# Re-staggering the second-half attention pipeline (scores, max, exp, transpose, values, output turn-back) across the LSTM steps

A Trainium2 kernel in raw Bass, reviewed for correctness before it was run.

## The reference

~~~python
import numpy as np
import jax
import jax.numpy as jnp
def _softmax(x, axis=-1):
    return jax.nn.softmax(x, axis=axis)
def _gelu(x):
    return jax.nn.gelu(x, approximate=True)
def _silu(x):
    return jax.nn.silu(x)
def _sigmoid(x):
    return jax.nn.sigmoid(x)
def _layernorm(x, axis=-1, eps=1e-05):
    m = jnp.mean(x, axis=axis, keepdims=True)
    v = jnp.var(x, axis=axis, keepdims=True)
    return (x - m) / jnp.sqrt(v + eps)
def _scatter_add(tgt, idx, src, axis=0):
    return tgt.at[idx].add(src)
def _segment_sum(src, seg, n):
    return jax.ops.segment_sum(src, seg, n)
kernel_name = 'mk_adaln_attn_ffn_d1_seqx_r8_1b65b6'
def setup_inputs(seed: int=0):
    np.random.seed(seed)
    _w = jnp.asarray
    def _rec_inputs():
        import jax
        import jax.numpy as jnp
        _rk = jax.random.key(seed)
        x = -5.13e-06 + 0.01765 * jax.random.normal(jax.random.fold_in(_rk, 1), (4, 256, 128), jnp.float32)
        _lenS = 256 - jax.random.randint(jax.random.fold_in(_rk, 7), (4,), 0, max(1, 256 // 4) + 1, jnp.int32)
        _lenS2 = 256 - jax.random.randint(jax.random.fold_in(_rk, 8), (4,), 0, max(1, 256 // 4) + 1, jnp.int32)
        cond_1024 = 0.0061147 + 1.02565 * jax.random.normal(jax.random.fold_in(_rk, 11), (4, 128), jnp.float32)
        return (x, cond_1024)
    x, cond_1024 = _rec_inputs()
    def _L0_cond_setup():
        import math
        import jax, jax.numpy as jnp
        import numpy as np
        EPS = 1e-07
        MAX_TANH_ARG = 1.0 - 1e-05
        def _norm(x):
            return jnp.sqrt(jnp.sum(x * x, axis=-1, keepdims=True)).clip(EPS)
        def logmap0(x):
            n = _norm(x)
            return jnp.arctanh(jnp.clip(n, EPS, MAX_TANH_ARG)) * x / n
        def expmap0(v):
            n = _norm(v)
            return jnp.tanh(n) * v / n
        def mobius_add(x, y):
            x2 = jnp.sum(x * x, -1, keepdims=True)
            y2 = jnp.sum(y * y, -1, keepdims=True)
            xy = jnp.sum(x * y, -1, keepdims=True)
            num = (1 + 2 * xy + y2) * x + (1 - x2) * y
            den = (1 + 2 * xy + x2 * y2).clip(EPS)
            return num / den
        def plin(x, w, b):
            return expmap0(logmap0(x) @ w + b)
        def layer_norm(x, eps=1e-06):
            m = x.mean(-1, keepdims=True)
            v = ((x - m) ** 2).mean(-1, keepdims=True)
            return (x - m) / jnp.sqrt(v + eps)
        def _beta(a, b):
            return math.exp(math.lgamma(a) + math.lgamma(b) - math.lgamma(a + b))
        D, H, FF = (128, 16, 512)
        HD = D // H
        BETA_N = _beta(D / 2, 0.5)
        BETA_H = _beta(HD / 2, 0.5)
        def _to_heads(p):
            B, S, _ = p.shape
            t = logmap0(p).reshape(B, S, H, HD) * (BETA_H / BETA_N)
            return expmap0(jnp.transpose(t, (0, 2, 1, 3)))
        def _from_heads(ph):
            B, _, S, _ = ph.shape
            t = logmap0(ph) * (BETA_N / BETA_H)
            t = jnp.transpose(t, (0, 2, 1, 3)).reshape(B, S, D)
            return expmap0(t)
        key = jax.random.key(seed)
        ks = jax.random.split(key, 20)
        B, S = (4, 128)
        x = expmap0(0.02 * jax.random.normal(ks[0], (B, S, D), jnp.float32))
        t_emb = jax.random.normal(ks[1], (B, 1, D), jnp.float32)
        g = lambda k, sh: 0.02 * jax.random.normal(k, sh, jnp.float32)
        return {'x': x, 't_emb': t_emb, 'w_q': g(ks[2], (D, D)), 'b_q': jnp.zeros((D,), jnp.float32), 'w_k': g(ks[3], (D, D)), 'b_k': jnp.zeros((D,), jnp.float32), 'w_v': g(ks[4], (D, D)), 'b_v': jnp.zeros((D,), jnp.float32), 'w_o': g(ks[5], (D, D)), 'b_o': jnp.zeros((D,), jnp.float32), 'w_f1': g(ks[6], (D, FF)), 'b_f1': jnp.zeros((FF,), jnp.float32), 'w_f2': g(ks[7], (FF, D)), 'b_f2': jnp.zeros((D,), jnp.float32), 'w_ada': g(ks[8], (D, 6 * D)), 'b_ada': jnp.zeros((6 * D,), jnp.float32)}
    _L0_cond_all = _L0_cond_setup()
    _L0_cond_in = {k: v for k, v in _L0_cond_all.items() if k in ('w_q', 'b_q', 'w_k', 'b_k', 'w_v', 'b_v', 'w_o', 'b_o', 'w_f1', 'b_f1', 'w_f2', 'b_f2', 'w_ada', 'b_ada')}
    del _L0_cond_all
    def _L0_attn_setup():
        import math
        import jax, jax.numpy as jnp
        import numpy as np
        D_MODEL = 128
        N_HEADS = 16
        D_K = D_MODEL // N_HEADS
        D_C = 32
        B, S = (2, 256)
        key = jax.random.key(seed)
        ks = jax.random.split(key, 7)
        sd = lambda fan_in: 1.0 / math.sqrt(fan_in)
        return {'x': jax.random.normal(ks[0], (B, S, D_MODEL), dtype=jnp.float32), 'W_dq': jax.random.uniform(ks[1], (D_MODEL, D_C), minval=-sd(D_MODEL), maxval=sd(D_MODEL), dtype=jnp.float32), 'W_uq': jax.random.uniform(ks[2], (D_C, N_HEADS * D_K), minval=-sd(D_C), maxval=sd(D_C), dtype=jnp.float32), 'W_dkv': jax.random.uniform(ks[3], (D_MODEL, D_C), minval=-sd(D_MODEL), maxval=sd(D_MODEL), dtype=jnp.float32), 'W_uk': jax.random.uniform(ks[4], (D_C, N_HEADS * D_K), minval=-sd(D_C), maxval=sd(D_C), dtype=jnp.float32), 'W_uv': jax.random.uniform(ks[5], (D_C, N_HEADS * D_K), minval=-sd(D_C), maxval=sd(D_C), dtype=jnp.float32), 'W_o': jax.random.uniform(ks[6], (N_HEADS * D_K, D_MODEL), minval=-sd(N_HEADS * D_K), maxval=sd(N_HEADS * D_K), dtype=jnp.float32)}
    _L0_attn_all = _L0_attn_setup()
    _L0_attn_in = {k: v for k, v in _L0_attn_all.items() if k in ('W_dq', 'W_uq', 'W_dkv', 'W_uk', 'W_uv', 'W_o')}
    del _L0_attn_all
    def _L0_cond2_setup():
        import jax, jax.numpy as jnp
        import numpy as np
        import math
        N, T, D, H = (64, 64, 128, 128)
        key = jax.random.key(seed)
        k1, k2, k3, k4 = jax.random.split(key, 4)
        x = jax.random.normal(k1, (N, T, D), dtype=jnp.float32)
        h0 = jax.random.normal(k2, (N, H), dtype=jnp.float32)
        Wx = jax.random.normal(k3, (D, 4 * H), dtype=jnp.float32) / math.sqrt(D)
        Wh = jax.random.normal(k4, (H, 4 * H), dtype=jnp.float32) / math.sqrt(H)
        b = jnp.zeros((4 * H,), dtype=jnp.float32)
        return {'x': x, 'h0': h0, 'Wx': Wx, 'Wh': Wh, 'b': b}
    _L0_cond2_all = _L0_cond2_setup()
    _L0_cond2_in = {k: v for k, v in _L0_cond2_all.items() if k in ('Wx', 'Wh', 'b')}
    del _L0_cond2_all
    def _L0_ffn_setup():
        import jax, jax.numpy as jnp
        import numpy as np
        N_EMBD = 128
        N_STATE = 512
        key = jax.random.key(seed)
        k_x, k_w1, k_b1, k_w2, k_b2 = jax.random.split(key, 5)
        x = jax.random.normal(k_x, (4, 256, N_EMBD), dtype=jnp.float32)
        w1 = jax.random.normal(k_w1, (N_EMBD, N_STATE), dtype=jnp.float32) * (1.0 / np.sqrt(N_EMBD))
        b1 = jax.random.normal(k_b1, (N_STATE,), dtype=jnp.float32) * 0.02
        w2 = jax.random.normal(k_w2, (N_STATE, N_EMBD), dtype=jnp.float32) * (1.0 / np.sqrt(N_STATE))
        b2 = jax.random.normal(k_b2, (N_EMBD,), dtype=jnp.float32) * 0.02
        return {'x': x, 'w1': w1, 'b1': b1, 'w2': w2, 'b2': b2}
    _L0_ffn_all = _L0_ffn_setup()
    _L0_ffn_in = {k: v for k, v in _L0_ffn_all.items() if k in ('w1', 'b1', 'w2', 'b2')}
    del _L0_ffn_all
    return {'x': x, 'cond_1024': cond_1024, 'L0_cond_w_q': _L0_cond_in['w_q'], 'L0_cond_b_q': _L0_cond_in['b_q'], 'L0_cond_w_k': _L0_cond_in['w_k'], 'L0_cond_b_k': _L0_cond_in['b_k'], 'L0_cond_w_v': _L0_cond_in['w_v'], 'L0_cond_b_v': _L0_cond_in['b_v'], 'L0_cond_w_o': _L0_cond_in['w_o'], 'L0_cond_b_o': _L0_cond_in['b_o'], 'L0_cond_w_f1': _L0_cond_in['w_f1'], 'L0_cond_b_f1': _L0_cond_in['b_f1'], 'L0_cond_w_f2': _L0_cond_in['w_f2'], 'L0_cond_b_f2': _L0_cond_in['b_f2'], 'L0_cond_w_ada': _L0_cond_in['w_ada'], 'L0_cond_b_ada': _L0_cond_in['b_ada'], 'L0_attn_W_dq': _L0_attn_in['W_dq'], 'L0_attn_W_uq': _L0_attn_in['W_uq'], 'L0_attn_W_dkv': _L0_attn_in['W_dkv'], 'L0_attn_W_uk': _L0_attn_in['W_uk'], 'L0_attn_W_uv': _L0_attn_in['W_uv'], 'L0_attn_W_o': _L0_attn_in['W_o'], 'L0_cond2_Wx': _L0_cond2_in['Wx'], 'L0_cond2_Wh': _L0_cond2_in['Wh'], 'L0_cond2_b': _L0_cond2_in['b'], 'L0_ffn_w1': _L0_ffn_in['w1'], 'L0_ffn_b1': _L0_ffn_in['b1'], 'L0_ffn_w2': _L0_ffn_in['w2'], 'L0_ffn_b2': _L0_ffn_in['b2']}
def reference(x, cond_1024, L0_cond_w_q, L0_cond_b_q, L0_cond_w_k, L0_cond_b_k, L0_cond_w_v, L0_cond_b_v, L0_cond_w_o, L0_cond_b_o, L0_cond_w_f1, L0_cond_b_f1, L0_cond_w_f2, L0_cond_b_f2, L0_cond_w_ada, L0_cond_b_ada, L0_attn_W_dq, L0_attn_W_uq, L0_attn_W_dkv, L0_attn_W_uk, L0_attn_W_uv, L0_attn_W_o, L0_cond2_Wx, L0_cond2_Wh, L0_cond2_b, L0_ffn_w1, L0_ffn_b1, L0_ffn_w2, L0_ffn_b2):
    import jax
    import jax.numpy as jnp
    def _L0_cond_ref(x, t_emb, w_q, b_q, w_k, b_k, w_v, b_v, w_o, b_o, w_f1, b_f1, w_f2, b_f2, w_ada, b_ada):
        import math
        import jax, jax.numpy as jnp
        import numpy as np
        EPS = 1e-07
        MAX_TANH_ARG = 1.0 - 1e-05
        def _norm(x):
            return jnp.sqrt(jnp.sum(x * x, axis=-1, keepdims=True)).clip(EPS)
        def logmap0(x):
            n = _norm(x)
            return jnp.arctanh(jnp.clip(n, EPS, MAX_TANH_ARG)) * x / n
        def expmap0(v):
            n = _norm(v)
            return jnp.tanh(n) * v / n
        def mobius_add(x, y):
            x2 = jnp.sum(x * x, -1, keepdims=True)
            y2 = jnp.sum(y * y, -1, keepdims=True)
            xy = jnp.sum(x * y, -1, keepdims=True)
            num = (1 + 2 * xy + y2) * x + (1 - x2) * y
            den = (1 + 2 * xy + x2 * y2).clip(EPS)
            return num / den
        def plin(x, w, b):
            return expmap0(logmap0(x) @ w + b)
        def layer_norm(x, eps=1e-06):
            m = x.mean(-1, keepdims=True)
            v = ((x - m) ** 2).mean(-1, keepdims=True)
            return (x - m) / jnp.sqrt(v + eps)
        def _beta(a, b):
            return math.exp(math.lgamma(a) + math.lgamma(b) - math.lgamma(a + b))
        D, H, FF = (128, 16, 512)
        HD = D // H
        BETA_N = _beta(D / 2, 0.5)
        BETA_H = _beta(HD / 2, 0.5)
        def _to_heads(p):
            B, S, _ = p.shape
            t = logmap0(p).reshape(B, S, H, HD) * (BETA_H / BETA_N)
            return expmap0(jnp.transpose(t, (0, 2, 1, 3)))
        def _from_heads(ph):
            B, _, S, _ = ph.shape
            t = logmap0(ph) * (BETA_N / BETA_H)
            t = jnp.transpose(t, (0, 2, 1, 3)).reshape(B, S, D)
            return expmap0(t)
        ada = t_emb @ w_ada + b_ada
        sh_msa, sc_msa, g_msa, sh_mlp, sc_mlp, g_mlp = jnp.split(ada, 6, axis=-1)
        residual = x
        xn = layer_norm(logmap0(x))
        xm = expmap0(xn * (1 + sc_msa) + sh_msa)
        q = _to_heads(plin(xm, w_q, b_q))
        k = _to_heads(plin(xm, w_k, b_k))
        v = _to_heads(plin(xm, w_v, b_v))
        qt, kt, vt = (logmap0(q), logmap0(k), logmap0(v))
        scores = jnp.einsum('bhqd,bhkd->bhqk', qt, kt) / math.sqrt(HD)
        attn = jax.nn.softmax(scores, axis=-1)
        out_h = expmap0(jnp.einsum('bhqk,bhkd->bhqd', attn, vt))
        attn_out = plin(_from_heads(out_h), w_o, b_o)
        attn_t = g_msa * logmap0(attn_out)
        x = mobius_add(residual, expmap0(attn_t))
        residual = x
        xn = layer_norm(logmap0(x))
        xm = expmap0(xn * (1 + sc_mlp) + sh_mlp)
        ff = plin(plin(xm, w_f1, b_f1), w_f2, b_f2)
        ff_t = g_mlp * logmap0(ff)
        return mobius_add(residual, expmap0(ff_t))
    def _L0_attn_ref(x, W_dq, W_uq, W_dkv, W_uk, W_uv, W_o):
        import math
        import jax, jax.numpy as jnp
        import numpy as np
        D_MODEL = 128
        N_HEADS = 16
        D_K = D_MODEL // N_HEADS
        D_C = 32
        B, S = (2, 256)
        Bx, Sx, _ = x.shape
        c_q = x @ W_dq
        Q = (c_q @ W_uq).reshape(Bx, Sx, N_HEADS, D_K)
        c_kv = x @ W_dkv
        K = (c_kv @ W_uk).reshape(Bx, Sx, N_HEADS, D_K)
        V = (c_kv @ W_uv).reshape(Bx, Sx, N_HEADS, D_K)
        scores = jnp.einsum('bqhd,bkhd->bhqk', Q, K) / math.sqrt(D_K)
        causal = jnp.tril(jnp.ones((Sx, Sx), dtype=bool))
        scores = jnp.where(causal, scores, -jnp.inf)
        attn = jax.nn.softmax(scores, axis=-1)
        out = jnp.einsum('bhqk,bkhd->bqhd', attn, V).reshape(Bx, Sx, N_HEADS * D_K)
        return out @ W_o
    def _L0_cond2_ref(x, h0, Wx, Wh, b):
        import jax, jax.numpy as jnp
        import numpy as np
        import math
        N, T, D, H = (64, 64, 128, 128)
        Hdim = h0.shape[1]
        xW = jnp.einsum('ntd,dg->ntg', x, Wx) + b
        def step(carry, xw_t):
            prev_h, prev_c = carry
            a = xw_t + prev_h @ Wh
            i = jax.nn.sigmoid(a[:, :Hdim])
            f = jax.nn.sigmoid(a[:, Hdim:2 * Hdim])
            o = jax.nn.sigmoid(a[:, 2 * Hdim:3 * Hdim])
            g = jnp.tanh(a[:, 3 * Hdim:])
            next_c = f * prev_c + i * g
            next_h = o * jnp.tanh(next_c)
            return ((next_h, next_c), next_h)
        c0 = jnp.zeros_like(h0)
        _, hs = jax.lax.scan(step, (h0, c0), jnp.swapaxes(xW, 0, 1))
        return jnp.swapaxes(hs, 0, 1)
    def _L0_ffn_ref(x, w1, b1, w2, b2):
        import jax, jax.numpy as jnp
        import numpy as np
        N_EMBD = 128
        N_STATE = 512
        h = jax.nn.gelu(jnp.einsum('bse,eh->bsh', x, w1) + b1, approximate=False)
        return jnp.einsum('bsh,he->bse', h, w2) + b2
    x = x + _L0_attn_ref(_L0_cond_ref(x, cond_1024[:, None, :], L0_cond_w_q, L0_cond_b_q, L0_cond_w_k, L0_cond_b_k, L0_cond_w_v, L0_cond_b_v, L0_cond_w_o, L0_cond_b_o, L0_cond_w_f1, L0_cond_b_f1, L0_cond_w_f2, L0_cond_b_f2, L0_cond_w_ada, L0_cond_b_ada), L0_attn_W_dq, L0_attn_W_uq, L0_attn_W_dkv, L0_attn_W_uk, L0_attn_W_uv, L0_attn_W_o)
    x = x + _L0_ffn_ref(_L0_cond2_ref(x, cond_1024, L0_cond2_Wx, L0_cond2_Wh, L0_cond2_b), L0_ffn_w1, L0_ffn_b1, L0_ffn_w2, L0_ffn_b2)
    return x
_drawn_inputs = setup_inputs
def setup_inputs(seed=0):
    import zlib
    import numpy as np
    out = dict(_drawn_inputs(seed))
    spreads = {'L0_cond_b_q': (0.0, 2.0),
     'L0_cond_b_k': (0.0, 2.0),
     'L0_cond_b_v': (0.0, 0.312),
     'L0_cond_b_o': (0.0, 0.1),
     'L0_cond_b_f1': (0.0, 0.1),
     'L0_cond_b_f2': (0.0, 0.1),
     'L0_cond_b_ada': (0.0, 0.1),
     'L0_cond2_b': (0.0, 0.1)}
    factors = {'L0_cond_w_q': 43.429,
     'L0_cond_w_k': 8.0,
     'L0_cond_w_v': 6.6,
     'L0_attn_W_dq': 64.0,
     'L0_attn_W_uq': 64.0,
     'L0_attn_W_uk': 64.0}
    for name, (base, spread) in spreads.items():
        noise = np.random.default_rng([zlib.crc32(name.encode()), seed]).standard_normal(out[name].shape)
        drawn = base * np.exp(spread * noise) if base else spread * noise
        out[name] = jnp.asarray(drawn.astype(out[name].dtype))
    for name, factor in factors.items():
        out[name] = (out[name] * factor).astype(out[name].dtype)
    return out
~~~

## The kernel before

This version passed the check below.

Parts that the change does not touch are left out, as marked.

~~~python
import math
from contextlib import ExitStack
import concourse.bass as bass
from concourse import mybir
ALU = mybir.AluOpType
ACT = mybir.ActivationFunctionType
AX = mybir.AxisListType
F32 = mybir.dt.float32
F16 = mybir.dt.float16
BF16 = mybir.dt.bfloat16
B, S, D, H = 4, 256, 128, 16
HD = D // H
FF = 512
P = 128
HALVES = S // P
TILES = B * HALVES
GROUP = 4
NG = H // GROUP
FC = FF // P
VP = 32
LN_EXP = "natural_log_exp_and_others"
TANH_EXP = "exp_and_others"
EPS = 1e-7
MAX_TANH_ARG = 1.0 - 1e-5
CLIP = math.atanh(0.9999899864196777)
LN_EPS = 1e-6
TINY = EPS * EPS
SERIES_TO = 0.25
def _beta(a, b):
    return math.exp(math.lgamma(a) + math.lgamma(b) - math.lgamma(a + b))
HEADS_UP = _beta(HD / 2, 0.5) / _beta(D / 2, 0.5)
SCALE = 1.0 / math.sqrt(HD)
MASKED = -1e30
QK_SCALE = 1024.0
SLOTS = 4
(X_SQ, ARG, IS_SMALL, LN_MINUS, LN_PLUS, N_SQ, ALPHA, V_FACTOR, NORM_SQ, U_NORM,
 XY, TANH_N, Y_FACTOR, Y_SQ, X_WEIGHT, U_WEIGHT, DENOM, F1_FACTOR, ROOT, NEWTON, GUARDED) = range(21)
SMALL_COLS = 21
STEPS = 32
CHUNKS = S // STEPS
H_SCALE = 2.0
ROUNDER = 1.5 * 2.0 ** 13
SMALLEST = 1e-20
W_SCALE = 16.0
A_SCALE = H_SCALE * W_SCALE
BF16_PARTS = 3
BIAS_ROWS = BF16_PARTS * 4
def adaln_attention_lstm_ffn(nc, x, cond, w_q, b_q, w_k, b_k, w_v, b_v, w_o, b_o, w_f1, b_f1, w_f2, b_f2,
                             w_ada, b_ada, W_dq, W_uq, W_dkv, W_uk, W_uv, W_o, Wx, Wh, b_g, w1, b1, w2, b2, out):
    with ExitStack() as ctx:
        def sb(name, shape, dt=F32):
            return ctx.enter_context(nc.sbuf_tensor(name, shape, dt))
        def ps(name, shape, dt=F32):
            return ctx.enter_context(nc.psum_tensor(name, shape, dt))
        def sem(name):
            return ctx.enter_context(nc.semaphore(name))
# ... lines 57 to 214 left out
        ms_mm = sem("ms_mm")
        mx_ready = sem("mx_ready")
        mp_ready = sem("mp_ready")
        mt_mm = sem("mt_mm")
        mt_ready = sem("mt_ready")
        mpv_mm = sem("mpv_mm")
        mo_copied = sem("mo_copied")
        mo_turned = sem("mo_turned")
        mo_normed = sem("mo_normed")
        moT_mm = sem("moT_mm")
        moT_ready = sem("moT_ready")
        bias_part = sem("bias_part")
        bias_ready = sem("bias_ready")
        wo_turned = sem("wo_turned")
        woT_ready = sem("woT_ready")
        wox_mm = sem("wox_mm")
        wox_ready = sem("wox_ready")
        x_turned = sem("x_turned")
        xT_ready = sem("xT_ready")
        w_ready = sem("w_ready")
        h_ready = sem("h_ready")
        hist_ready = sem("hist_ready")
        keep_mm = sem("keep_mm")
        emit_mm = sem("emit_mm")
        new_mm = sem("new_mm")
        keep_act = sem("keep_act")
        emit_act = sem("emit_act")
        new_act = sem("new_act")
        kept = sem("kept")
        c_new = sem("c_new")
        th_act = sem("th_act")
        sig_ready = sem("sig_ready")
        inv_ready = sem("inv_ready")
        ff_mm = sem("ff_mm")
        gel_ready = sem("gel_ready")
        y_mm = sem("y_mm")
        y_ready = sem("y_ready")
        stored = [sem("stored_even"), sem("stored_odd")]
        block = ctx.enter_context(nc.Block())
        qk_f = q_tm[:].rearrange("p a t h d -> p (a t h) d")
        def doubled(a):
            return a.unsqueeze(2).to_broadcast([P, TILES * H, 2, HD])
        x_tiles = x.rearrange("b (h p) d -> p (b h) d", p=P)
        x_steps = x.rearrange("b (c t) d -> b t c d", t=STEPS)
        out_steps = out.rearrange("b (c t) d -> c t b d", t=STEPS)
        def row(a):
            return a.rearrange("(a n) -> a n", a=1)
        def spread(a, n=P):
            return row(a).partition_broadcast(n).rearrange("p a n -> p (a n)")
        def column(a, c):
            return a.rearrange("(c p) -> p c", c=c)
        def flat(a):
            return a.rearrange("p t n -> p (t n)")
        UNITS = [(0, g, b, 0) for g in range(NG) for b in range(B)]
        UNITS += [(1, g, b, i) for g in range(NG) for b in range(B) for i in range(2)]
        GROUPS = [(half, g, b) for half in range(HALVES) for g in range(NG) for b in range(B)]
        FIRST_UNITS = B * NG
        SECOND_UNITS = 2 * B * NG
        ADA_PARTS = ((0, 2 * D), (2 * D, 6 * D))
        INPUT_PARTS = 11
        INPUTS_FROM = 17
        slot_of = {t: divmod(t, 3) for t in range(3 * (SECOND_UNITS + 4))}
        NO_SLOT = (S, 0)
        TAIL_FROM = 3 * (SECOND_UNITS + 3) + 2
        FFN_FROM = S // 2
        FFN_EVERY = 16
        PIECES = [(c, 0, P) for c in range(CHUNKS - 1)] + [(CHUNKS - 1, 0, P - VP), (CHUNKS - 1, P - VP, P)]
        LAST = len(PIECES) - 1
        FFN_STEPS = [FFN_FROM + FFN_EVERY * c for c in range(CHUNKS - 1)] + [S - VP // B]
        ffn_of = {t0 + i: (p, i) for p, t0 in enumerate(FFN_STEPS) for i in range(min(FFN_EVERY, S - t0))}
        NO_PIECE = (LAST, S)
        UP_AT = ({i: range(i, i + 1) for i in range(FC)}, {i: range(2 * i, 2 * i + 2) for i in range(2)})
        GELU_AT = ({i + FC: range(i, i + 1) for i in range(FC)}, {2: range(FC)})
        DOWN_AT = ({i + 4: range(i, i + 1) for i in range(FC + 2)}, {2: range(0, 2), 3: range(2, 4), 4: range(4, 6)})
        RESULT_AT = (11, 7)
        def squeezed(p):
            return int(p == LAST - 1)
        def keep_bank(c):
            return bank[:, 3 + c // 4, (c % 4) * P:(c % 4 + 1) * P].rearrange("p (t b) -> p t b", b=B)
        def emit_bank(c):
            return bank[:, 5 - c // 4 * 4, (c % 4) * P:(c % 4 + 1) * P].rearrange("p (t b) -> p t b", b=B)
        def new_bank(c):
            return bank[:, 6 + c // 2 % 2, (c % 2) * 2 * P:(c % 2 + 1) * 2 * P].rearrange("p (t g b) -> p t g b", g=2, b=B)
        def turn_bank(m):
            return 2 + m % 2 if m < FIRST_UNITS else 2
        def back_bank(g):
            return bank[:, 5, 0:P] if g < FIRST_UNITS else bank[:, 4, P:2 * P]
        def up_bank(c):
            return bank[:, c % 2 * 3, :]
        def down_bank(c):
            return bank[:, 2, c % 2 * D:(c % 2 + 1) * D]
        def group_of(m):
            return m if m < FIRST_UNITS else FIRST_UNITS + (m - FIRST_UNITS) // 2
        def last_unit(g):
            return g if g < FIRST_UNITS else FIRST_UNITS + 2 * (g - FIRST_UNITS) + 1
        def blocks(m):
            half, g, b, i = UNITS[m]
            if half == 0:
                return [(GROUP * g + j, j, 0) for j in range(GROUP)]
            return [(GROUP * g + 2 * i + j, 2 * i + j, kc) for j in range(2) for kc in range(2)]
        f1_tm, f1T, f1_sq = (
            [q_sq[:].rearrange("p a t h d -> p (a t h d)")[:, (2 * i + k) * FF:(2 * i + k + 1) * FF] for k in range(2)] for i in range(3))
        @block.sync
        def _(sp):
            sp.dma_start(cond4[:], cond).then_inc(ld_ada, 16)
            sp.dma_start(ada_w[:], w_ada).then_inc(ld_ada, 16)
            sp.dma_start(ada_b[:], row(b_ada)).then_inc(ld_ada, 16)
            sp.dma_start(wqkv[:, 0, :], w_q).then_inc(ld_qkv, 16)
            sp.dma_start(wqkv[:, 1, :], w_k).then_inc(ld_qkv, 16)
            sp.dma_start(wqkv[:, 2, :], w_v).then_inc(ld_qkv, 16)
            sp.dma_start(bqkv[:, 0, :], spread(b_q)).then_inc(ld_qkv, 16)
            sp.dma_start(bqkv[:, 1, :], spread(b_k)).then_inc(ld_qkv, 16)
            sp.dma_start(bqkv[:, 2, :], spread(b_v)).then_inc(ld_qkv, 16)
            sp.dma_start(wo_c[:], w_o).then_inc(ld_cff, 16)
            sp.dma_start(bo_c[:], spread(b_o)).then_inc(ld_cff, 16)
            sp.dma_start(wf1[:], w_f1).then_inc(ld_cff, 16)
            sp.dma_start(bf1_all[:], spread(b_f1)).then_inc(ld_cff, 16)
            sp.dma_start(wf2[:], w_f2.rearrange("(c p) d -> p c d", p=P)).then_inc(ld_cff, 16)
            sp.dma_start(bf2[:], spread(b_f2)).then_inc(ld_cff, 16)
            sp.dma_start(wd[:, 0, :], W_dq).then_inc(ld_mla, 16)
            sp.dma_start(wd[:, 1, :], W_dkv).then_inc(ld_mla, 16)
            sp.dma_start(wu[0:32, 0, :], W_uq).then_inc(ld_mla, 16)
            sp.dma_start(wu[32:64, 0, :], W_uk).then_inc(ld_mla, 16)
            sp.dma_start(wu[32:64, 1, :], W_uv).then_inc(ld_mla, 16)
            sp.dma_start(wo_m[:], W_o).then_inc(ld_mla, 16)
            for w_s, w_d in ((wx, Wx), (wh, Wh)):
                src = w_d.rearrange("k (g n) -> k g n", g=4)
# ... lines 342 to 412 left out
        def _(act):
# ... lines 414 to 494 left out
            act.wait_ge(w_ready, 6)
            nc.scalar.activation(wha[:].rearrange("p g n -> p (g n)"), wh[:].rearrange("p g n -> p (g n)"), ACT.Copy).then_inc(w_ready, 1)
            nc.scalar.mul(whn[:].rearrange("p g n -> p (g n)"), wh[:].rearrange("p g n -> p (g n)"), -1.0).then_inc(w_ready, 1)
            nc.scalar.mul(h0[:], condT[:], H_SCALE).then_inc(w_ready, 1)
            nc.scalar.preload_act_table_set(LN_EXP)
            front_roots(2)
            squared(v_tm)
            root(col(GUARDED), col(V_FACTOR))
            for k in range(2):
                act.wait_ge(v_turned, 3 + k)
                nc.scalar.activation(vT[:, 4 * k:4 * k + 4, :].rearrange("p t n -> p (t n)"), bank[:, k, :], ACT.Copy).then_inc(vT_ready, 1)
            for t in range(TILES):
                act.wait_ge(f1_biased, t + 1)
                nc.scalar.activation(f1_sq[t % 2], f1_tm[t % 2], ACT.Square, accum_out=small[:, F1_FACTOR, t:t + 1]).then_inc(f1_norm, 1)
            root(col(GUARDED), col(F1_FACTOR))
            join_roots(2)
            act.wait_ge(wo_turned, 1)
            nc.scalar.activation(woT, bank[:, 4, 0:P], ACT.Copy).then_inc(woT_ready, 1)
            act.wait_ge(wox_mm, 1)
            nc.scalar.activation(wox[:].rearrange("p g n -> p (g n)"), bank[:, 5, :], ACT.Copy).then_inc(wox_ready, 1)
            for k in range(2):
                act.wait_ge(co_turned, k + 1)
                nc.scalar.activation(vT[:, 4 * k:4 * k + 4, :].rearrange("p t n -> p (t n)"), bank[:, k, :], ACT.Copy).then_inc(co_ready, 1)
            for k in range(2):
                act.wait_ge(mq_mm, k + 1)
                nc.scalar.mul(flat(qT[:, 4 * k:4 * k + 4, :]), bank[:, 2 + k, :], SCALE).then_inc(mq_ready, 1)
            for k in range(2):
                act.wait_ge(x_turned, k + 1)
                nc.scalar.activation(xT[:, 512 * k:512 * k + 512], bank[:, k, :], ACT.Copy).then_inc(xT_ready, 1)
            def m_exp(m, part=None):
                n = P * (UNITS[m][0] + 1)
                per = 512 // n
                js = range(per) if part is None else [part]
                if js[0] == 0:
                    act.wait_ge(mx_ready, m + 1)
                    if m >= 2:
                        act.wait_ge(mt_mm, m - 1)
                for j in js:
                    ins = nc.scalar.activation(p_mla[:, m % 2, j * n:(j + 1) * n], bank[:, m % 2, j * n:(j + 1) * n],
                                               ACT.Exp, bias=mx[:, m % 2, j:j + 1])
                if js[-1] == per - 1:
                    ins.then_inc(mp_ready, 1)
            def m_weights(m):
                act.wait_ge(mt_mm, m + 1)
                if m >= 2:
                    act.wait_ge(mpv_mm, m - 1)
                nc.scalar.activation(pt_mla[:, m % 2, :], bank[:, 2 + m % 2, :], ACT.Copy).then_inc(mt_ready, 1)
            for m in range(FIRST_UNITS):
                m_exp(m)
                if m:
                    m_weights(m - 1)
            m_weights(FIRST_UNITS - 1)
            def gelu(p, fs=range(FC)):
                c, a, z = PIECES[p]
                if fs[0] == 0:
                    act.wait_ge(ff_mm, p + 1)
                    if 2 <= p < LAST:
                        act.wait_ge(y_mm, p - 1)
                for f in fs:
                    nc.scalar.activation(gel[:, c % 2, f, a:z], up_bank(c)[:, f * P + a:f * P + z], ACT.Gelu,
                                         scale=-1.0 / H_SCALE, bias=b1s[:, f:f + 1]).then_inc(gel_ready, 1)
            def act_jobs(t):
                m, w = slot_of.get(t, NO_SLOT)
                if w in (0, 1) and 1 <= m <= SECOND_UNITS:
                    yield lambda: m_exp(FIRST_UNITS + m - 1, w)
                p, i = ffn_of.get(t, NO_PIECE)
                if i in GELU_AT[squeezed(p)]:
                    yield lambda: gelu(p, GELU_AT[squeezed(p)][i])
            for t in range(S):
                k = t % 2
                c, i = divmod(t, STEPS)
                if t == 0:
                    act.wait_ge(c_new, 1)
                act.wait_ge(keep_mm, t + 1)
                nc.scalar.activation(keep[:, k, :], keep_bank(c)[:, i], ACT.Tanh, scale=1.0 / A_SCALE).then_inc(keep_act, 1)
                act.wait_ge(emit_mm, t + 1)
                nc.scalar.activation(emit[:, k, :], emit_bank(c)[:, i], ACT.Tanh, scale=1.0 / A_SCALE).then_inc(emit_act, 1)
                act.wait_ge(new_mm, t + 1)
                nc.scalar.activation(cell_f[:, k, :, 1:3].rearrange("p b s -> p s b"), new_bank(c)[:, i], ACT.Tanh,
                                     scale=1.0 / A_SCALE).then_inc(new_act, 1)
                act.wait_ge(c_new, t + 2)
                nc.scalar.activation(hid_a[:, k, :, 0:4:3], cell[:, k, :, 3].unsqueeze(2).to_broadcast([P, B, 2]), ACT.Tanh,
                                     scale=-1.0).then_inc(th_act, 1)
                for job in act_jobs(t):
                    job()
            gelu(LAST)
        @block.vector
        def _(vec):
            counts = {}
            def go(ins, signal=None):
                s = dve if signal is None else signal
                ins.then_inc(s, 1)
                counts[id(s)] = counts.get(id(s), 0) + 1
                return s
            def done(s=dve):
                vec.wait_ge(s, counts[id(s)])
            def step(ins, signal=None):
                done(go(ins, signal))
            V = nc.vector
            def wide(a):
                return a.unsqueeze(2).to_broadcast([P, TILES, D])
            def statistics(src):
                for t in range(TILES):
                    go(V.bn_stats(st6[:, t, :], src[:, t, :]))
                done()
                for t in range(TILES):
                    go(V.bn_aggr(mv[:, t, :], st6[:, t, :]))
                done()
            vec.wait_ge(ld_x, 16)
            statistics(x_tm)
            vec.wait_ge(ld_ada, 48)
            step(V.tensor_scalar(ada_b[:, D:2 * D], ada_b[:, D:2 * D], 1.0, None, ALU.add))
            step(V.tensor_scalar(ada_b[:, 4 * D:5 * D], ada_b[:, 4 * D:5 * D], 1.0, None, ALU.add))
            vec.wait_ge(cond_t, 1)
            go(V.tensor_copy(condT[:], bank[:, 0, 0:B]), cond_ready)
            step(V.tensor_copy(condR[:], bank[:, 0, 0:B].unsqueeze(2).to_broadcast([P, B, P])), cond_ready)
            def col(k):
                return small[:, k, :]
            def rsqrt(a, y, t, asked_since=0):
                vec.wait_ge(roots_out, counts[id(roots_in)] - asked_since)
                step(V.tensor_tensor(t, y, y, ALU.mult))
                step(V.scalar_tensor_tensor(t, t, -0.5, a, ALU.mult, ALU.mult))
                step(V.scalar_tensor_tensor(y, t, 1.5, y, ALU.add, ALU.mult))
            def half(a, k):
                n = a.shape[1] // 2
                return a[:, n * k:n * (k + 1)]
            def norms(dst):
                for k in range(2):
# ... lines 623 to 797 left out
                vec.wait_ge(mv_mm, k + 1)
                V.tensor_copy(vaug[:, 4 * k:4 * k + 4, :, 0:HD], bank[:, 6 + k, :].rearrange("p (t h d) -> p t h d", t=4, h=H)).then_inc(mv_ready, 1)
            def m_max(m):
                half = UNITS[m][0]
                n = P * (half + 1)
                vec.wait_ge(ms_mm, m + 1)
                if m >= 2:
                    vec.wait_ge(mp_ready, m - 1)
                V.tensor_reduce(mx[:, m % 2, 0:512 // n], bank[:, m % 2, :].rearrange("p (j n) -> p j n", n=n), AX.X, ALU.max,
                                negate=True).then_inc(mx_ready, 1)
            def m_weights(m):
                vec.wait_ge(mt_mm, m + 1)
                if m >= 2:
                    vec.wait_ge(mpv_mm, m - 1)
                V.tensor_copy(pt_mla[:, m % 2, :], bank[:, turn_bank(m), :]).then_inc(mt_ready, 1)
            def m_out(g):
                vec.wait_ge(mpv_mm, last_unit(g) + 1)
                if g >= 2:
                    vec.wait_ge(mo_turned, g - 1)
                V.tensor_copy(oTs[:, g % 2, 0:P], bank[:, 4, 0:P]).then_inc(mo_copied, 1)
            def m_norm(g):
                half, hg, b = GROUPS[g]
                vec.wait_ge(mo_turned, g + 1)
                tr = back_bank(g).rearrange("p (j v) -> p j v", j=GROUP)
                step(V.reciprocal(rdm[:, g % 2], tr[:, :, HD]))
                o4 = o_tm[:].rearrange("p t (g j d) -> p t g j d", g=NG, d=HD)
                V.tensor_tensor(o4[:, HALVES * b + half, hg], tr[:, :, 0:HD],
                                rdm[:, g % 2].unsqueeze(2).to_broadcast([P, GROUP, HD]), ALU.mult).then_inc(mo_normed, 1)
            def m_oT(half):
                vec.wait_ge(moT_mm, half + 1)
                for a, z in ((0, STEPS), (STEPS, P)):
                    V.tensor_copy(oT[:, half * 512 + a * B:half * 512 + z * B].rearrange("p (t b) -> p t b", b=B),
                                  bank[:, 0, :].rearrange("p (b t) -> p t b", b=B)[:, a:z, :]).then_inc(moT_ready, 1)
            m_max(0)
            for m in range(FIRST_UNITS):
                if m + 1 < FIRST_UNITS:
                    m_max(m + 1)
                if m >= 1:
                    m_out(m - 1)
                if m >= 2:
                    m_norm(m - 2)
            m_out(FIRST_UNITS - 1)
            m_norm(FIRST_UNITS - 2)
            m_norm(FIRST_UNITS - 1)
            for tile in (cell_f, cell_a, cell, hid_f, hid_a):
                go(V.memset(tile[:], 0.0))
            done()
            go(V.memset(cell_f[:, :, :, 3], 0.5))
            go(V.memset(cell_a[:, :, :, 0:2], 1.0))
            go(V.memset(hid_f[:, :, :, 2], -1.0))
            go(V.memset(hid_a[:, :, :, 1:3], ROUNDER))
            done()
            step(V.memset(keep[:], 0.0), c_new)
            m_oT(0)
            def result(p):
                c, a, z = PIECES[p]
                vec.wait_ge(y_mm, p + 1)
                vec.wait_ge(ld_xtb, 64)
                if 2 <= p < LAST:
                    vec.wait_ge(stored[c % 2], 16 * (c // 2))
                V.tensor_tensor(o_sb[a:z, c % 2, :], down_bank(c)[a:z], x_tb[a:z, c, :], ALU.add).then_inc(y_ready, 1)
            def vec_jobs(t):
                m, w = slot_of.get(t, NO_SLOT)
                if w == 2 and m < SECOND_UNITS:
                    yield lambda: m_max(FIRST_UNITS + m)
                if w == 0 and 2 <= m <= SECOND_UNITS + 1:
                    yield lambda: m_weights(FIRST_UNITS + m - 2)
                if w == 1 and m >= 4 and m % 2 == 0 and m <= SECOND_UNITS + 2:
                    yield lambda: m_out(FIRST_UNITS + (m - 4) // 2)
                if w == 1 and m >= 5 and m % 2 == 1 and m <= SECOND_UNITS + 3:
                    yield lambda: m_norm(FIRST_UNITS + (m - 5) // 2)
                if t == TAIL_FROM + 1:
                    yield lambda: m_oT(1)
                p, i = ffn_of.get(t, NO_PIECE)
                if i == RESULT_AT[squeezed(p)]:
                    yield lambda: result(p)
            for t in range(S):
                k = t % 2
                vec.wait_ge(keep_act, t + 1)
                V.scalar_tensor_tensor(cell_a[:, k, :, 2], keep[:, k, :], 1.0, cell[:, 1 - k, :, 3], ALU.add, ALU.mult).then_inc(kept, 1)
                vec.wait_ge(emit_act, t + 1)
                V.tensor_scalar(hid_f[:, k, :, 1:5:3], emit[:, k, :].unsqueeze(2).to_broadcast([P, B, 2]), 1.0, SMALLEST,
                                ALU.add, ALU.max).then_inc(sig_ready, 1)
                vec.wait_ge(new_act, t + 1)
                vec.wait_ge(kept, t + 1)
                V.tensor_tensor_scan(cell[:, k].rearrange("p b s -> p (b s)"), cell_f[:, k].rearrange("p b s -> p (b s)"),
                                     cell_a[:, k].rearrange("p b s -> p (b s)"), 0.0, ALU.mult, ALU.add).then_inc(c_new, 1)
                vec.wait_ge(sig_ready, t + 1)
                V.reciprocal(hid_f[:, k, :, 3], hid_f[:, k, :, 1]).then_inc(inv_ready, 1)
                vec.wait_ge(th_act, t + 1)
                vec.wait_ge(inv_ready, t + 1)
                V.tensor_tensor_scan(hid[:, k].rearrange("p b s -> p (b s)"), hid_f[:, k].rearrange("p b s -> p (b s)"),
                                     hid_a[:, k].rearrange("p b s -> p (b s)"), 0.0, ALU.mult, ALU.add).then_inc(h_ready, 1)
                V.tensor_tensor(hist[:, t, :], hid_f[:, k, :, 1], hid_a[:, k, :, 0], ALU.mult).then_inc(hist_ready, 1)
                for job in vec_jobs(t):
                    job()
            result(LAST)
        @block.tensor
        def _(pe):
            T = nc.tensor
            pe.wait_ge(consts, 5)
            pe.wait_ge(ld_ada, 48)
            T.transpose(bank[:, 0, 0:B], cond4[:], ident[0:B, 0:B]).then_inc(cond_t, 1)
            pe.wait_ge(cond_ready, 2)
            for k, (a, z) in enumerate(ADA_PARTS):
                per = 512 // (z - a)
                for bb in range(B):
                    y = bank[:, 1 + 2 * k + bb // per, bb % per * (z - a):(bb % per + 1) * (z - a)]
                    T.matmul(y, ones[:], ada_b[:, a:z], start=True, stop=False)
                    ins = T.matmul(y, condR[:, bb], ada_w[:, a:z], start=False, stop=True)
                    if bb % per == per - 1:
                        ins.then_inc(ada_mm, 1)
            def turn8(src, base, signal, ready=None, count=0):
                for k in range(2):
                    if ready is not None:
                        pe.wait_ge(ready, count + k + 1)
                    for t in range(4):
                        ins = T.transpose(bank[:, base + k, t * P:(t + 1) * P], src(4 * k + t), ident[:])
                    ins.then_inc(signal, 1)
            turn8(lambda t: v_tm[:, t, :], 0, v_turned, sq_in)
            pe.wait_ge(ld_qkv, 96)
            for t in range(TILES):
                pe.wait_ge(vT_ready, 1 + t // 4)
                if t >= 4:
                    pe.wait_ge(qkv_ready, t - 3)
                T.matmul(bank[:, 2 + t % 4, 0:3 * D], vT[:, t, :], wqkv[:].rearrange("p a n -> p (a n)"), start=True, stop=True).then_inc(qkv_mm, 1)
            pe.wait_ge(consts, 8)
            for pair, low, base, signal in ((q_pair, q_low, NG, q_turned), (k_pair, k_low, 0, k_turned)):
                pe.wait_ge(low, 1)
                stacks = pair.rearrange("p (t g j) s d -> p t g (j s d)", t=TILES, g=NG)
                for g in range(NG):
                    for t in range(TILES):
                        ins = T.transpose(bank[:, base + g, :].bitcast(F16)[:, t * P:(t + 1) * P], stacks[:, t, g], identh[:])
                    ins.then_inc(signal, 1)
# ... lines 932 to 966 left out
            N = 2 * B * NG
# ... lines 968 to 998 left out
            ins.then_inc(w_mla_mm, 1)
            turn8(lambda t: v_tm[:, t, :], 0, v_turned, v_ready)
            pe.wait_ge(vT_ready, 4)
            def f1_product(t):
# ... lines 1003 to 1029 left out
            T.matmul(bank[:, 5, :], woT, wx[:].rearrange("p g n -> p (g n)"), start=True, stop=True).then_inc(wox_mm, 1)
            turn8(lambda t: v_tm[:, t, :], 0, co_turned, cond_out)
            pe.wait_ge(w_mla_ready, 2)
            for j, signal in ((0, mq_mm), (1, mk_mm)):
# ... lines 1034 to 1041 left out
            def m_scores(m, part=None):
                half, g, b, i = UNITS[m]
                n = P * (half + 1)
                per = 512 // n
                if m == FIRST_UNITS and part == 0:
                    pe.wait_ge(moT_ready, 2)
                if part in (None, 0) and m >= 2:
                    pe.wait_ge(mp_ready, m - 1)
                js = range(per) if part is None else [part]
# ... lines 1051 to 1059 left out
                if js[-1] == per - 1:
                    ins.then_inc(ms_mm, 1)
            def m_turn(m, blocks=range(4)):
                if blocks[0] == 0:
                    pe.wait_ge(mp_ready, m + 1)
# ... lines 1065 to 1070 left out
            def m_values(m, parts=range(4)):
# ... lines 1072 to 1083 left out
                if parts[-1] == 3:
                    ins.then_inc(mpv_mm, 1)
            def m_back(g):
                pe.wait_ge(mo_copied, g + 1)
                if g >= 1:
                    pe.wait_ge(mo_normed, g)
                T.transpose(back_bank(g), oTs[:, g % 2, 0:P], ident[:]).then_inc(mo_turned, 1)
            def m_turn_out(half):
# ... lines 1092 to 1094 left out
                ins.then_inc(moT_mm, 1)
            gate_outs = (emit_bank, lambda c: new_bank(c)[:, :, 0, :], keep_bank, lambda c: new_bank(c)[:, :, 1, :])
            def bias_of(c, gates):
                if gates == "keep":
# ... lines 1099 to 1107 left out
            def inputs_of(c, i):
# ... lines 1109 to 1112 left out
                else:
                    if i == 7 and c in (1, 4):
                        pe.wait_ge(moT_ready, 2 if c == 1 else 4)
                    attended_of(c, i - 7)
# ... lines 1117 to 1124 left out
            pe.wait_ge(consts, 11)
            pe.wait_ge(xT_ready, 2)
            bias_of(0, "new")
            for gate in (1, 3):
                input_of(0, gate)
            pe.wait_ge(mk_ready, 2)
            pe.wait_ge(qz_group[0], 16 * GROUP)
            pe.wait_ge(zeros, 4)
            m_scores(0)
            for m in range(FIRST_UNITS):
                if m + 1 < FIRST_UNITS:
                    if (m + 1) % B == 0:
                        pe.wait_ge(qz_group[(m + 1) // B], 16 * GROUP)
                    m_scores(m + 1)
                if m >= 1:
                    m_values(m - 1)
                m_turn(m)
                if m >= 2:
                    m_back(m - 2)
            m_values(FIRST_UNITS - 1)
            m_back(FIRST_UNITS - 2)
            bias_of(0, "keep")
            input_of(0, 2)
            m_back(FIRST_UNITS - 1)
            m_turn_out(0)
            bias_of(0, "emit")
            input_of(0, 0)
            pe.wait_ge(wox_ready, 1)
            pe.wait_ge(moT_ready, 1)
            for gate in range(4):
                attended_of(0, gate)
            pe.wait_ge(w_ready, 10)
            def ffn_up(p, fs=range(FC)):
                c, a, z = PIECES[p]
                if fs[0] == 0:
                    pe.wait_ge(hist_ready, STEPS * c + z // B)
                    if p >= 2:
                        pe.wait_ge(gel_ready, FC * (p if p == LAST else p - 1))
                for f in fs:
                    ins = T.matmul(up_bank(c)[:, f * P + a:f * P + z], w1s[:, f * P:(f + 1) * P],
                                   hist[:, c * STEPS + a // B:c * STEPS + z // B, :].rearrange("p t b -> p (t b)"), start=True, stop=True)
                if fs[-1] == FC - 1:
                    ins.then_inc(ff_mm, 1)
            def ffn_down(p, parts):
                c, a, z = PIECES[p]
                y = down_bank(c)[a:z]
                at = dict(tile_position=(0, a)) if z - a <= VP else {}
                for i in parts:
                    if i == 0:
                        if 1 <= p < LAST:
                            pe.wait_ge(y_ready, p)
                        T.matmul(y, ones[:, a:z], b2s[:], start=True, stop=False, **at)
                    elif i == 1:
                        T.matmul(y, oT[:, c * P + a:c * P + z], wo_m[:], start=False, stop=False, **at)
                    else:
                        pe.wait_ge(gel_ready, FC * p + i - 1)
                        ins = T.matmul(y, gel[:, c % 2, i - 2, a:z], w2s[:, i - 2, :], start=False, stop=(i == FC + 1), **at)
                if parts[-1] == FC + 1:
                    ins.then_inc(y_mm, 1)
            def pe_jobs(t):
                m, w = slot_of.get(t, NO_SLOT)
                if w in (0, 1) and m < SECOND_UNITS:
                    yield lambda: m_scores(FIRST_UNITS + m, w)
                if w == 1 and 2 <= m <= SECOND_UNITS + 1:
                    yield lambda: m_values(FIRST_UNITS + m - 2, range(0, 2))
                if w == 2 and 1 <= m <= SECOND_UNITS:
                    yield lambda: m_turn(FIRST_UNITS + m - 1)
                if w == 2 and 2 <= m <= SECOND_UNITS + 1:
                    yield lambda: m_values(FIRST_UNITS + m - 2, range(2, 4))
                if w == 2 and m >= 4 and m % 2 == 0 and m <= SECOND_UNITS + 2:
                    yield lambda: m_back(FIRST_UNITS + (m - 4) // 2)
                if t == TAIL_FROM:
                    yield lambda: m_turn_out(1)
                p, i = ffn_of.get(t, NO_PIECE)
                if i in UP_AT[squeezed(p)]:
                    yield lambda: ffn_up(p, UP_AT[squeezed(p)][i])
                if i in DOWN_AT[squeezed(p)]:
                    yield lambda: ffn_down(p, DOWN_AT[squeezed(p)][i])
                i = t % STEPS - INPUTS_FROM
                if 0 <= i < INPUT_PARTS and t < S - STEPS:
                    yield lambda: pe.wait_ge(new_act, t + 1)
                    yield lambda: inputs_of(t // STEPS + 1, i)
            keep_gate, emit_gate, new_gates = range(2, 3), range(0, 1), range(1, 4, 2)
            for t in range(S):
                k = (t + 1) % 2
                c, i = divmod(t, STEPS)
                if t:
                    pe.wait_ge(h_ready, t)
                def add(gates):
                    for gate in gates:
                        acc = gate_outs[gate](c)[:, i]
                        if t == 0:
                            ins = T.matmul(acc, wh[:, gate, :], h0[:], start=False, stop=True, skip_group_check=True)
                        else:
                            T.matmul(acc, wha[:, gate, :], hid[:, k, :, 2], start=False, stop=True, skip_group_check=True)
                            T.matmul(acc, whb[:, gate, :], hid[:, k, :, 2], start=False, stop=True, skip_group_check=True)
                            ins = T.matmul(acc, whn[:, gate, :], hid[:, k, :, 4], start=False, stop=True, skip_group_check=True)
                    return ins
                add(keep_gate).then_inc(keep_mm, 1)
                add(emit_gate).then_inc(emit_mm, 1)
                add(new_gates).then_inc(new_mm, 1)
                for job in pe_jobs(t):
                    job()
            ffn_down(LAST, range(0, 2))
            ffn_up(LAST)
            ffn_down(LAST, range(2, FC + 2))
_INS = ['x', 'cond_1024', 'L0_cond_w_q', 'L0_cond_b_q', 'L0_cond_w_k', 'L0_cond_b_k', 'L0_cond_w_v', 'L0_cond_b_v',
        'L0_cond_w_o', 'L0_cond_b_o', 'L0_cond_w_f1', 'L0_cond_b_f1', 'L0_cond_w_f2', 'L0_cond_b_f2', 'L0_cond_w_ada',
        'L0_cond_b_ada', 'L0_attn_W_dq', 'L0_attn_W_uq', 'L0_attn_W_dkv', 'L0_attn_W_uk', 'L0_attn_W_uv', 'L0_attn_W_o',
        'L0_cond2_Wx', 'L0_cond2_Wh', 'L0_cond2_b', 'L0_ffn_w1', 'L0_ffn_b1', 'L0_ffn_w2', 'L0_ffn_b2']
def kernel(**inputs):
    import numpy as np
    import concourse.bacc as bacc
    from concourse.bass_utils import run_bass_kernel_spmd
    nc = bacc.Bacc("TRN2", target_bir_lowering=False, num_devices=1)
    arrays, args = {}, []
    for name in _INS:
        a = np.ascontiguousarray(inputs[name])
        arrays[f"in_{name}"] = a
        args.append(nc.dram_tensor(f"in_{name}", a.shape, mybir.dt.from_np(a.dtype), kind="ExternalInput").ap())
    args.append(nc.dram_tensor("out_y", (B, S, D), F32, kind="ExternalOutput").ap())
    adaln_attention_lstm_ffn(nc, *args)
    r = run_bass_kernel_spmd(nc, [arrays], core_ids=[0])
    return r.results[0]["out_y"]
~~~

## The change

The second causal half of the attention runs as small jobs slipped between the 256 LSTM steps, three steps to a slot. The change starts each unit's max and exp one step earlier and splits the four weight transposes of a unit over two steps. It also moves the output copy, turn-back and normalisation of each head group earlier, so that the next group's value products no longer wait for them. The tail (`m_turn_out(1)`, `m_oT(1)`) then starts two steps sooner.

~~~diff
--- before.py
+++ after.py
@@ -274,9 +274,9 @@
         INPUT_PARTS = 11
         INPUTS_FROM = 17
         slot_of = {t: divmod(t, 3) for t in range(3 * (SECOND_UNITS + 4))}
         NO_SLOT = (S, 0)
-        TAIL_FROM = 3 * (SECOND_UNITS + 3) + 2
+        TAIL_FROM = 3 * (SECOND_UNITS + 3)
         FFN_FROM = S // 2
         FFN_EVERY = 16
         PIECES = [(c, 0, P) for c in range(CHUNKS - 1)] + [(CHUNKS - 1, 0, P - VP), (CHUNKS - 1, P - VP, P)]
         LAST = len(PIECES) - 1
@@ -554,10 +554,12 @@
                     nc.scalar.activation(gel[:, c % 2, f, a:z], up_bank(c)[:, f * P + a:f * P + z], ACT.Gelu,
                                          scale=-1.0 / H_SCALE, bias=b1s[:, f:f + 1]).then_inc(gel_ready, 1)
             def act_jobs(t):
                 m, w = slot_of.get(t, NO_SLOT)
-                if w in (0, 1) and 1 <= m <= SECOND_UNITS:
-                    yield lambda: m_exp(FIRST_UNITS + m - 1, w)
+                if w == 2 and m < SECOND_UNITS:
+                    yield lambda: m_exp(FIRST_UNITS + m, 0)
+                if w == 0 and 1 <= m <= SECOND_UNITS:
+                    yield lambda: m_exp(FIRST_UNITS + m - 1, 1)
                 p, i = ffn_of.get(t, NO_PIECE)
                 if i in GELU_AT[squeezed(p)]:
                     yield lambda: gelu(p, GELU_AT[squeezed(p)][i])
             for t in range(S):
@@ -857,16 +859,16 @@
                     vec.wait_ge(stored[c % 2], 16 * (c // 2))
                 V.tensor_tensor(o_sb[a:z, c % 2, :], down_bank(c)[a:z], x_tb[a:z, c, :], ALU.add).then_inc(y_ready, 1)
             def vec_jobs(t):
                 m, w = slot_of.get(t, NO_SLOT)
-                if w == 2 and m < SECOND_UNITS:
+                if w == 1 and m < SECOND_UNITS:
                     yield lambda: m_max(FIRST_UNITS + m)
                 if w == 0 and 2 <= m <= SECOND_UNITS + 1:
                     yield lambda: m_weights(FIRST_UNITS + m - 2)
-                if w == 1 and m >= 4 and m % 2 == 0 and m <= SECOND_UNITS + 2:
-                    yield lambda: m_out(FIRST_UNITS + (m - 4) // 2)
-                if w == 1 and m >= 5 and m % 2 == 1 and m <= SECOND_UNITS + 3:
-                    yield lambda: m_norm(FIRST_UNITS + (m - 5) // 2)
+                if w == 2 and m >= 3 and m % 2 == 1 and m <= SECOND_UNITS + 1:
+                    yield lambda: m_out(FIRST_UNITS + (m - 3) // 2)
+                if w == 2 and m >= 4 and m % 2 == 0 and m <= SECOND_UNITS + 2:
+                    yield lambda: m_norm(FIRST_UNITS + (m - 4) // 2)
                 if t == TAIL_FROM + 1:
                     yield lambda: m_oT(1)
                 p, i = ffn_of.get(t, NO_PIECE)
                 if i == RESULT_AT[squeezed(p)]:
@@ -1184,16 +1186,18 @@
             def pe_jobs(t):
                 m, w = slot_of.get(t, NO_SLOT)
                 if w in (0, 1) and m < SECOND_UNITS:
                     yield lambda: m_scores(FIRST_UNITS + m, w)
+                if w == 0 and 2 <= m <= SECOND_UNITS + 1:
+                    yield lambda: m_turn(FIRST_UNITS + m - 2, range(2, 4))
+                if w == 0 and m >= 4 and m % 2 == 0 and m <= SECOND_UNITS + 2:
+                    yield lambda: m_back(FIRST_UNITS + (m - 4) // 2)
                 if w == 1 and 2 <= m <= SECOND_UNITS + 1:
                     yield lambda: m_values(FIRST_UNITS + m - 2, range(0, 2))
                 if w == 2 and 1 <= m <= SECOND_UNITS:
-                    yield lambda: m_turn(FIRST_UNITS + m - 1)
+                    yield lambda: m_turn(FIRST_UNITS + m - 1, range(0, 2))
                 if w == 2 and 2 <= m <= SECOND_UNITS + 1:
                     yield lambda: m_values(FIRST_UNITS + m - 2, range(2, 4))
-                if w == 2 and m >= 4 and m % 2 == 0 and m <= SECOND_UNITS + 2:
-                    yield lambda: m_back(FIRST_UNITS + (m - 4) // 2)
                 if t == TAIL_FROM:
                     yield lambda: m_turn_out(1)
                 p, i = ffn_of.get(t, NO_PIECE)
                 if i in UP_AT[squeezed(p)]:
~~~

## The check

The check is the build for the chip, then a run in the instruction-level simulator with its race detector on. The run must end, and the outputs must be finite and agree with the reference within bounds. The ways it can end:

A. it passes
B. a data race: two accesses to the same memory (SBUF, PSUM or DRAM) that nothing orders, a PSUM bank conflict among them
C. a semaphore race: a wait that different increments can meet, or an increment or clear that is not ordered with a wait and can change what the wait sees
D. deadlock or hang: instructions wait on each other for ever, whether the build finds the cycle, the simulator stops, or the run times out
E. NaN or inf turns up in an output or on the way
F. wrong values: finite, but they differ from the reference by more than the check allows
G. a read of memory that was never written or still holds another tile's data, or an access out of bounds
H. the build refuses the kernel: no space, an operand or instruction that the hardware rules do not allow, or a check of the builder such as low-precision accumulation
I. the chip stops the program with an error

## The review, before the run

Notation: FIRST_UNITS = 16, SECOND_UNITS = 32, slot m covers t = 3m..3m+2, and second-half units and groups are numbered from 0.

**Coverage.** All ranges are complete.
- Scores, max, exp and both turn halves each cover units 0..31.
- `m_out` at odd m 3..33, `m_back` at even m 4..34 and `m_norm` at even m 4..34 each cover groups 0..15.
- `m_exp` part 0 does the waiting and part 1 increments `mp_ready`, so there is still one increment per unit.

**Scores banks 0/1.** `m_max(m)` at w=1 waits on `ms_mm`. `m_exp(m, 0)` at w=2 waits on `mx_ready` and on `mt_mm` m-1, whose transposes end at slot m w=0. `m_scores` waits on `mp_ready` before reusing the bank. Safe.

**Transpose bank 2.** `m_turn(m, 0:2)` is at slot m+1 w=2. `m_values(m-1, 0:2)` one step earlier consumes `pt_mla`, so PE has already waited for `m_weights(m-1)`. `m_weights(m)` needs `mt_mm`, which should be raised only by the last block. That line is left out, but the parameter `blocks` and its `blocks[0] == 0` guard imply it. Safe.

**Deadlock.** `m_back(g)` at slot 2g+4 w=0 needs `m_out(g)` from slot 2g+3 w=2 and `m_norm(g-1)` from slot 2g+2 w=2. Both are earlier. `m_out` waits for value products of its own step, and those need no DVE job of that step. No cycle found.

**Tail.** The last `m_norm` is at t=104, `m_turn_out(1)` at 105 and `m_oT(1)` at 106. Chunk 4 inputs start at t=113, the `moT_ready` 4 wait comes at t=120, and bank 0 is reused from t=128. Safe.

**Bank 4, the least trusted place.** Value products go to `bank[:, 4, 0:P]`. In the second half `back_bank` is `bank[:, 4, P:2 * P]`. The columns differ but the bank is the same. The Trainium skill's PSUM page says two engines must be kept apart per bank and 32-partition quadrant, even at disjoint columns.

The kernel follows that rule elsewhere. `ffn_down` waits `y_ready` p although its columns alternate. `inputs_of` is preceded by a `new_act` wait.

- Old order: `m_values(2g+2, 2:4)`, then `m_back(g)`, both at slot 2g+4 w=2. `m_norm(g)` followed at slot 2g+5 w=1. Only the odd unit's products could meet `m_norm(g)`.
- New order: `m_back(g)` is at slot 2g+4 w=0. The even unit's products follow at w=1 and w=2, and `m_norm(g)` is also at w=2.

The w=1 products are ordered. DVE's step waits for activations that depend on matmuls PE issues after those jobs.

The w=2 products are not. PE issues `m_values(2g+2, 2:4)` after its `new_mm` of that step. DVE reaches `m_norm(g)` in the same step, and its only PE wait there is `vec.wait_ge(mo_turned, g + 1)`, met two steps earlier. `mpv_mm` is not awaited by `m_norm`.

PE cannot be waiting for `m_norm(g)` either. The left-out part of `m_values` did not change. A wait there on `mo_normed` g+1 for the even unit would have hung the old version, where `m_back(g)` came after those products.

By the usual 32-row head layout, the w=2 products write partitions 32-63 while `m_norm` reads all 128. This occurs for g = 0..14. PE probably finishes first in time, but nothing orders the pair.

**Accumulation.** Parts 0:2 and 2:4 appear to be complete two-matmul groups per head, so `m_back` between units clears no open group. Bytes are disjoint and the arithmetic is unchanged, so values should hold.

**Doubt.** If the detector looks only at bytes or at real overlap in time, this passes.

Chances: A 0.29, B 0.59, C 0.02, D 0.05, E 0.01, F 0.02, G 0.01, H 0.01, I 0.00.
Forecast: B

## The result

The version failed with a data race.

~~~text
PsumBankConflict: PSUM bank conflict (core 0): DVE READ(bank) and the earlier PE WRITE(bank) both use PSUM bank 4, partitions 32-63, and nothing orders them: the earlier instruction is PE instruction #909 and engine DVE is only synchronized with PE instructions through #905. Two engines may not access one 2048-byte PSUM bank within the same 32-partition quadrant at the same time, reads included and whether or not their bytes overlap (here partitions 32-63 on PE and 0-127 on DVE): the bank is one single-ported RAM per partition and the hardware does not arbitrate. On trn2 the NEFF runs to completion and NRT reports TRAINIUM_NC_ERROR_TYPE_PSUM_COLLISION (NRT_EXEC_COMPLETED_WITH_ERR, code 1004), a colliding read can return corrupted data and a colliding Activation or DVE write is mostly dropped; measured for every pairing of a PE write, an Activation read or write and a DVE read or write in one block, clean across quadrants and across banks. Order the two with a semaphore wait, or put them on different banks. (neuron-cc's scheduler fences such pairs, in a pass concourse does not run; Tile serializes the accesses to each PSUM bank.)
Prior Instruction I-8605 :  PE Matmult out=[dt.float32@bank_set+133120:[[4096, 32], [1, 128]]] in=[dt.float32@q_sq_set+1408:[[3072, 128], [1, 128]], dt.float32@vaug_set+1568:[[4096, 128], [1, 32]]] start_tensor_calc=False stop_tensor_calc=True tile_size=(128, 32) tile_position=(0, 32)  update:S[mpv_mm]++1
Current Instruction I-3922 : DVE Reciprocal wait:S[mo_turned]>=17 out=[dt.float32@rdm_set:[[8, 128], [1, 4]]] in=[dt.float32@bank_set+2184:[[4096, 128], [32, 4]]]  update:S[dve_chain]++1
~~~

## The repair

A later version passed the same check. Against the failing version:

~~~diff
--- before.py
+++ after.py
@@ -814,18 +814,20 @@
                 V.tensor_copy(pt_mla[:, m % 2, :], bank[:, turn_bank(m), :]).then_inc(mt_ready, 1)
             def m_out(g):
                 vec.wait_ge(mpv_mm, last_unit(g) + 1)
                 if g >= 2:
                     vec.wait_ge(mo_turned, g - 1)
                 V.tensor_copy(oTs[:, g % 2, 0:P], bank[:, 4, 0:P]).then_inc(mo_copied, 1)
             def m_norm(g):
                 half, hg, b = GROUPS[g]
                 vec.wait_ge(mo_turned, g + 1)
+                if half == 1:
+                    vec.wait_ge(mpv_mm, min(last_unit(g) + 2, len(UNITS)))
                 tr = back_bank(g).rearrange("p (j v) -> p j v", j=GROUP)
                 step(V.reciprocal(rdm[:, g % 2], tr[:, :, HD]))
                 o4 = o_tm[:].rearrange("p t (g j d) -> p t g j d", g=NG, d=HD)
                 V.tensor_tensor(o4[:, HALVES * b + half, hg], tr[:, :, 0:HD],
                                 rdm[:, g % 2].unsqueeze(2).to_broadcast([P, GROUP, HD]), ALU.mult).then_inc(mo_normed, 1)
             def m_oT(half):
                 vec.wait_ge(moT_mm, half + 1)
                 for a, z in ((0, STEPS), (STEPS, P)):
                     V.tensor_copy(oT[:, half * 512 + a * B:half * 512 + z * B].rearrange("p (t b) -> p t b", b=B),
~~~

## Why

The fault lies in where the change puts `m_back` and `m_norm` relative to value products in the same PSUM bank. In the second half, value products go to `bank[:, 4, 0:P]`, and `back_bank` is `bank[:, 4, P:2 * P]`. The bytes are disjoint, but the bank is the same.

**Which instructions.** The DVE read waits for `mo_turned` >= 17. With `vec.wait_ge(mo_turned, g + 1)` this is g = 16, the first second-half group, whose units are 16 and 17. Its offset 2184 is 2048 + 128 + 8: bank 4, column P + HD, which is `tr[:, :, HD]`.

The PE write's offset 133120 is 32 * 4096 + 2048: partition 32, bank 4, column 0. Its `mpv_mm` increment marks a unit's last product. Units 16 and 17 were already awaited by `m_out(16)`, which needs `mpv_mm` >= 18. The writer is therefore unit 18, an even unit whose second head falls on partitions 32-63.

**Order of events.** `m_norm(16)` runs at m = 4, w = 2, which is t = 14. At that step PE runs `m_turn(19, range(0, 2))` and then `m_values(18, range(2, 4))`, both after its `new_mm` increment. DVE's normal waits at t = 14 reach PE only through that step's gate matmuls. `mo_turned` was raised by `m_back(16)`, which the change moved to w = 0 (t = 12). Nothing DVE waits for covers the two PE jobs that follow the gates.

The numbers agree. If #905 is the last gate matmul, two transposes and two products end at #909. This assumes one instruction per block and per part, since those bodies are partly left out.

**Why the old version was ordered here.** Its `m_norm(g)` ran at w = 1 of the next slot. PE ran `m_back(g)` after the even unit's products, so the `mo_turned` wait in `m_norm` already covered them. By then DVE had also waited for activations of later gate matmuls, which PE issues after the even unit's products. Moving `m_back` ahead of the w = 2 products removed the first order, and moving `m_norm` to w = 2, beside `m_values(..., range(2, 4))`, removed the second. The race needs both moves.

**The repair.** `vec.wait_ge(mpv_mm, min(last_unit(g) + 2, len(UNITS)))` asks for 17 + 2 = 19 at g = 16, so unit 18 must be complete. The increment sits on the product itself, and the wait precedes both DVE reads. This is a true ordering and does more than silence the check. It forms no cycle: unit 18's weights come from `m_weights` at w = 0 of the same slot, earlier on DVE, and the later version passed.

`min(...)` serves the last group, g = 31. There 47 + 2 = 49 would exceed the 48 increments that exist.

`if half == 1` limits the wait to where it is needed, because first-half `back_bank` is bank 5. It also prevents a hang (not run). `m_norm(15)` comes before the LSTM loop on DVE and would wait for unit 16's products. Those need `m_max(16)`, which comes later on DVE.

The moved `m_max` and `m_exp` jobs, the split of `m_turn` and the earlier `TAIL_FROM` stay as they were in the repaired version. They are not the fault.

**Not settled.** Only the first conflict is reported. By the schedule the same pairing recurs for second-half groups 1 to 14, which no run shows separately. The printed lines do not show how the old version ordered the odd unit's products against `m_norm`.

## On a chip

It could do harm. The Trainium skill's PSUM page says the hardware does not arbitrate such accesses, that a real overlap ends in status 1004, and that colliding reads mostly return wrong data. Whether they overlap in this kernel is not shown: by code order PE has only two short jobs left while DVE still waits through two tanh activations, so PE would usually finish first, but nothing guarantees it.

## The review in hindsight

The review forecast the right letter and the right pair of instructions. The deciding step was comparing banks and not columns: "The columns differ but the bank is the same."

It then asked which PE instruction DVE's last wait really covers. It separated the w=1 products, ordered through the next step's activations, from the w=2 products, which PE issues after its `new_mm`. The tool's "only synchronized with PE instructions through #905" fits the same boundary.

It also ruled out the reverse order through the unseen part of `m_values`. A wait there on `mo_normed` g+1 for the even unit would have hung the old version, so PE could not be holding those products back for `m_norm(g)`. The partitions it inferred, 32-63 against all 128, are those in the message.

Its doubt was that a detector might look only at bytes or at overlap in time. The message answers it: bytes need not overlap, and the lack of an ordering is enough.

## What to carry to other kernels

When jobs are moved between steps of a software pipeline, list for each PSUM bank every engine that touches it in the new step, by bank and 32-partition quadrant and not by columns. For each pair, find the last instruction of the other engine that a wait actually covers; work issued after that instruction is uncovered, even if it is usually finished by then. An order that came free from a later step's waits, or from a signal issued after the work, can be lost when the reader or the signalling instruction moves earlier; check whether it now needs a wait of its own on the producing instruction's semaphore. Check that such a wait never asks for more increments than exist. On a trip whose producer depends on the waiter the wait would hang, so check what else keeps the two accesses apart there before leaving it out.
